# A change to a kernel

A Trainium2 kernel in Tile for eight cores. Each change is traced through the code before it is run; then its result is given, and at the end why.

## The inputs

From the reference program:

~~~python
kernel_name = 'mk_flamingo_gated_d1_seqx_r8_c8734d'
~~~

The reference program's inputs, by name, type and shape, before any split over the cores:

~~~text
x: bfloat16 [16, 128, 256]
ctx_2048: bfloat16 [16, 128, 256]
g_xattn: bfloat16 [1]
g_ffn: bfloat16 [1]
L0_xattn_theta_w: bfloat16 [64, 128]
L0_xattn_theta_b: bfloat16 [64]
L0_xattn_phi_w: bfloat16 [64, 128]
L0_xattn_phi_b: bfloat16 [64]
L0_xattn_g_w: bfloat16 [64, 128]
L0_xattn_g_b: bfloat16 [64]
L0_xattn_ln_gamma: bfloat16 [64, 256]
L0_xattn_ln_beta: bfloat16 [64, 256]
L0_xattn_out_w: bfloat16 [128, 64]
L0_xattn_out_b: bfloat16 [128]
L0_ffn_w_gate: bfloat16 [1024, 256]
L0_ffn_w_up: bfloat16 [1024, 256]
L0_ffn_w_down: bfloat16 [256, 1024]
~~~

## The kernel

This version passes the check below. Lines that stand in the diff are not repeated here, as marked.

~~~python
import concourse.tile as tile
from concourse import bass, mybir
from concourse.libnrt import PhysicalAddress, get_dma_mask_from_physical, logical_to_physical_core_id
from concourse.masks import make_identity
F32 = mybir.dt.float32
BF = mybir.dt.bfloat16
I16 = mybir.dt.int16
OP = mybir.AluOpType
ACT = mybir.ActivationFunctionType
AX = mybir.AxisListType
ET = mybir.EngineType
R = 8
ALL = [list(range(8))]
B2 = 2
EPS = 1e-5
def input_shard_spec():
    ax = ("core_a", "core_b", "hbm")
    return {
        "x": (ax, None, None),
        "ctx_2048": (ax, None, None),
        "L0_ffn_w_gate": (ax, None),
        "L0_ffn_w_up": (ax, None),
        "L0_ffn_w_down": (None, ax),
    }
def kernel(tc: tile.TileContext, ins: dict, outs: list) -> None:
    nc = tc.nc
# ... lines 27 to 32 stand in the diff
        tc.tile_pool(name="psB", bufs=1, space=bass.MemoryType.PSUM) as psB,
        tc.tile_pool(name="psX", bufs=1, space=bass.MemoryType.PSUM) as psX,
        tc.tile_pool(name="psG", bufs=4, space=bass.MemoryType.PSUM) as psG,
# ... lines 36 to 336 stand in the diff
                masks = [get_dma_mask_from_physical(phys(r), phys(0)) for r in range(R)]
                if rank == 0:
                    cc.wait_inc(recv, sum(bin(m).count("1") for m in masks[1:]), acquire=[every[:]])
                    continue
                pa0 = PhysicalAddress.from_phys(phys(0), node_id=arm.node_id_4)
                cc.remote_dma(every[:, b, rank, :], fin[:, b, :], remote_sem=recv, pid=pa0.pnc,
# ... lines 343 to 346 stand in the diff
~~~

## The check

Each version is built for the chip and then run in the instruction-level simulator with its race detector on. The run must end, and the outputs must be finite and agree with the reference within bounds. A version can fail by a data race, a semaphore race, a deadlock, NaN or inf, wrong values, a read of memory that it has not written, or a refusal by the build. The simulator fills memory that was never written with NaN and refuses most reads of bytes that still belong to an earlier tile. Tile gives a tile its slot at its first write; tiles of one tag take their slots in the order in which the code first writes them, while other ready work may be reordered; a deadlock over slots is found when the kernel is built.

## Change 1, to the kernel above

~~~diff
--- before.py
+++ after.py
@@ -27,6 +27,7 @@
     out = outs[0]
     V, S, G, T = nc.vector, nc.scalar, nc.gpsimd, nc.tensor
     row = lambda n: ins[n].rearrange("(o p) -> o p", o=1)
+    col = lambda n: ins[n].rearrange("(p o) -> p o", o=1)
     with (
         tc.tile_pool(name="sb", bufs=1) as sb,
         tc.tile_pool(name="psA", bufs=2, space=bass.MemoryType.PSUM) as psA,
@@ -36,301 +37,391 @@
     ):
         def t_(shape, dt, name):
             return sb.tile(shape, dt, name=name)
+        filed = []
+        def at(when, fn, *a, **k):
+            filed.append((when, len(filed), lambda: fn(*a, **k)))
+        P = {}
+        def psum(when, pool, tag, name, shape, dt=F32):
+            def make():
+                P[name] = pool.tile(shape, dt, tag=tag, name=name)
+            filed.append((when - 1e-4, len(filed), make))
+        def at_(when, fn):
+            filed.append((when, len(filed), fn))
         x_sb = t_([128, B2, 256], BF, "x_sb")
         ctx_sb = t_([128, B2, 256], BF, "ctx_sb")
         wtp = t_([128, 128], BF, "wtp")
-        wgu = t_([128, 2, 256], BF, "wgu")
-        wdn = t_([128, 2, 128], BF, "wdn")
+        wraw = t_([128, 3, 256], BF, "wraw")
         gw = t_([64, 128], BF, "gw")
         ow = t_([128, 64], BF, "ow")
         gam = t_([128, 256], BF, "gam")
         bet = t_([128, 256], BF, "bet")
-        brow = t_([1, 320], BF, "brow")
+        gbz = t_([128, 64], BF, "gbz")
+        bcol = t_([128, 3], BF, "bcol")
+        b3 = t_([128, 3], F32, "b3")
         gs = t_([128, 2], BF, "gs")
         ident = t_([128, 128], BF, "ident")
+        ones = t_([128, 128], BF, "ones")
+        avg = t_([128, 64], F32, "avg")
+        epst = t_([128, 1], F32, "epst")
+        k3 = {"a": t_([128, 3, 1], BF, "k3a"), "w": t_([128, 3, 1], BF, "k3w")}
+        nident, i24, ni24 = (t_([128, 128], BF, n) for n in ("nident", "i24", "ni24"))
+        g_sb = t_([128, B2, 2, 65], BF, "g_sb")
+        owT = t_([128, B2, 128], BF, "owT")
+        every = t_([128, B2, R, 256], BF, "every")
+        wT = t_([128, 768], BF, "wT")
+        wall = t_([128, R, 512], BF, "wall")
+        walld = t_([128, R, 256], BF, "walld")
+        wperm = t_([128, 768], BF, "wperm")
         make_identity(nc, ident[:])
         nc.sync.dma_start(x_sb[:], ins["x"].rearrange("b d t -> d b t"))
         nc.sync.dma_start(wtp[0:64, :], ins["L0_xattn_theta_w"][:, :])
         nc.sync.dma_start(wtp[64:128, :], ins["L0_xattn_phi_w"][:, :])
         nc.sync.dma_start(ctx_sb[:], ins["ctx_2048"].rearrange("b d t -> d b t"))
-        nc.sync.dma_start(wgu[:, 0, :], ins["L0_ffn_w_gate"][:, :])
-        nc.sync.dma_start(wgu[:, 1, :], ins["L0_ffn_w_up"][:, :])
-        nc.sync.dma_start(wdn[:], ins["L0_ffn_w_down"].rearrange("(c p) i -> p c i", p=128))
-        G.dma_start(brow[:, 0:64], row("L0_xattn_theta_b"))
-        G.dma_start(brow[:, 64:128], row("L0_xattn_phi_b"))
+        nc.sync.dma_start(wraw[:, 0, :], ins["L0_ffn_w_gate"][:, :])
+        nc.sync.dma_start(wraw[:, 1, :], ins["L0_ffn_w_up"][:, :])
+        nc.sync.dma_start(wraw[:, 2, :].rearrange("p (c i) -> p c i", c=2),
+                          ins["L0_ffn_w_down"].rearrange("(c p) i -> p c i", p=128))
+        V.memset(gbz[:], 0.0)
+        G.dma_start(bcol[0:64, 0:1], col("L0_xattn_theta_b"))
+        G.dma_start(bcol[0:64, 1:2], col("L0_xattn_phi_b"))
         G.dma_start(gw[:], ins["L0_xattn_g_w"][:, :])
-        G.dma_start(brow[:, 128:192], row("L0_xattn_g_b"))
         G.dma_start(gs[:, 0:1], ins["g_xattn"].rearrange("(p o) -> p o", o=1).to_broadcast([128, 1]))
         G.dma_start(gs[:, 1:2], ins["g_ffn"].rearrange("(p o) -> p o", o=1).to_broadcast([128, 1]))
+        G.dma_start(gbz[0:1, :], row("L0_xattn_g_b"))
         nc.sync.dma_start(ow[:], ins["L0_xattn_out_w"][:, :])
-        nc.sync.dma_start(brow[:, 192:320], row("L0_xattn_out_b"))
+        nc.sync.dma_start(bcol[:, 2:3], col("L0_xattn_out_b"))
         for h in range(2):
             nc.sync.dma_start(gam[64 * h:64 * h + 64, :], ins["L0_xattn_ln_gamma"][:, :])
             nc.sync.dma_start(bet[64 * h:64 * h + 64, :], ins["L0_xattn_ln_beta"][:, :])
         S.preload_act_table_set("natural_log_exp_and_others")
-        ones = t_([128, 512], BF, "ones")
         V.memset(ones[:], 1.0)
-        avg = t_([128, 64], F32, "avg")
         V.memset(avg[:], 1.0 / 128)
-        epst = t_([128, 1], F32, "epst")
         V.memset(epst[:], EPS)
-        k3 = {}
         for nm_, top in (("a", 1.875), ("w", 1.5)):
-            k3[nm_] = t_([128, 3, 1], BF, "k3" + nm_)
             for i, v in enumerate((0.25, top, -top)):
                 V.memset(k3[nm_][:, i, :], v)
-        g_sb = t_([128, B2, 2, 65], BF, "g_sb")
         V.memset(g_sb[:, :, :, 64:65], 1.0)
-        nident, i24, ni24 = (t_([128, 128], BF, n) for n in ("nident", "i24", "ni24"))
-        V.tensor_scalar(nident[:], ident[:], -1.0, None, OP.mult)
-        V.tensor_scalar(i24[:], ident[:], 24.0, None, OP.mult)
-        V.tensor_scalar(ni24[:], ident[:], -24.0, None, OP.mult)
-        every = t_([128, B2, R, 256], BF, "every")
-        def limits(u, nb, groups, kk, pre):
-            uf = u.rearrange("p (g j n) -> p g j n", g=groups, j=32)
-            shp = [128, groups, 32, nb]
-            c = t_(shp, BF, pre + "c")
-            t = t_(shp, BF, pre + "t")
-            m = t_([128, groups, 16, nb], BF, pre + "m")
-            lims = t_([128, 3, groups * nb], BF, pre + "lims")
-            V.tensor_scalar(c[:].bitcast(I16), uf.bitcast(I16), 0x7F80, None, OP.bitwise_and)
-            V.tensor_tensor(m[:], c[:, :, 0:16, :], c[:, :, 16:32, :], OP.max)
-            k = 8
-            while k >= 1:
-                V.tensor_tensor(m[:, :, 0:k, :], m[:, :, 0:k, :], m[:, :, k:2 * k, :], OP.max)
-                k //= 2
-            if groups == 1:
-                eb = m[:, 0, 0:1, :].to_broadcast([128, 3, nb])
-                V.tensor_tensor(lims[:], eb, k3[kk][:].to_broadcast([128, 3, nb]), OP.mult)
-            else:
-                eb = m[:, :, 0, :].unsqueeze(1).to_broadcast([128, 3, groups, nb])
-                V.tensor_tensor(lims[:].rearrange("p a (g n) -> p a g n", g=groups), eb,
-                                k3[kk][:].unsqueeze(3).to_broadcast([128, 3, groups, nb]), OP.mult)
-            lim = lambda i: lims[:, i, :].rearrange("p (g o n) -> p g o n", g=groups, o=1).to_broadcast(shp)
-            V.tensor_tensor(c[:], c[:], lim(0), OP.max)
-            V.tensor_tensor(t[:], uf, lim(1), OP.min)
-            V.tensor_tensor(t[:], t[:], lim(2), OP.max)
-            return t, c
-        flat = lambda a: a[:].rearrange("p g j n -> p (g j n)")
-        def quant(u, nb, groups, cmul, kk, pre):
-            t, c = limits(u, nb, groups, kk, pre)
-            V.tensor_scalar(c[:], c[:], cmul, None, OP.mult)
-            V.tensor_tensor(t[:], t[:], c[:], OP.add)
-            return flat(t), flat(c)
-        def qtrans(ps, tf, cf, k, j=None):
-            j = k if j is None else j
-            d = slice(k * 128, (k + 1) * 128)
-            e = slice(j * 128, (j + 1) * 128)
-            T.matmul(ps[:, d], tf[:, e], ident[:], start=True, stop=False)
-            T.matmul(ps[:, d], cf[:, e], nident[:], start=False, stop=True)
+        V.memset(owT[:], 0.0)
+        at(11.85, V.tensor_scalar, nident[:], ident[:], -1.0, None, OP.mult)
+        at(11.86, V.tensor_scalar, i24[:], ident[:], 24.0, None, OP.mult)
+        at(11.87, V.tensor_scalar, ni24[:], ident[:], -24.0, None, OP.mult)
+        class Quant:
+            def __init__(self, u, nb, groups, kk, pre):
+                self.nb, self.groups, self.kk = nb, groups, kk
+                self.uf = u.rearrange("p (g j n) -> p g j n", g=groups, j=32)
+                self.shp = [128, groups, 32, nb]
+                self.c = t_(self.shp, BF, pre + "c")
+                self.t = t_(self.shp, BF, pre + "t")
+                self.m = t_([128, groups, 16, nb], BF, pre + "m")
+                self.lims = t_([128, 3, groups * nb], BF, pre + "lims")
+                self.tf = self.t[:].rearrange("p g j n -> p (g j n)")
+                self.cf = self.c[:].rearrange("p g j n -> p (g j n)")
+            def lim(self, i):
+                return self.lims[:, i, :].rearrange("p (g o n) -> p g o n", g=self.groups, o=1).to_broadcast(self.shp)
+            def mask(self):
+                V.tensor_scalar(self.c[:].bitcast(I16), self.uf.bitcast(I16), 0x7F80, None, OP.bitwise_and)
+            def tree(self, k):
+                c, m = self.c, self.m
+                if k == 16:
+                    V.tensor_tensor(m[:], c[:, :, 0:16, :], c[:, :, 16:32, :], OP.max)
+                else:
+                    V.tensor_tensor(m[:, :, 0:k, :], m[:, :, 0:k, :], m[:, :, k:2 * k, :], OP.max)
+            def limits(self):
+                g, nb, k = self.groups, self.nb, k3[self.kk]
+                if g == 1:
+                    eb = self.m[:, 0, 0:1, :].to_broadcast([128, 3, nb])
+                    V.tensor_tensor(self.lims[:], eb, k[:].to_broadcast([128, 3, nb]), OP.mult)
+                else:
+                    eb = self.m[:, :, 0, :].unsqueeze(1).to_broadcast([128, 3, g, nb])
+                    V.tensor_tensor(self.lims[:].rearrange("p a (g n) -> p a g n", g=g), eb,
+                                    k[:].unsqueeze(3).to_broadcast([128, 3, g, nb]), OP.mult)
+            def cmax(self):
+                V.tensor_tensor(self.c[:], self.c[:], self.lim(0), OP.max)
+            def tmin(self):
+                V.tensor_tensor(self.t[:], self.uf, self.lim(1), OP.min)
+            def tmax(self):
+                V.tensor_tensor(self.t[:], self.t[:], self.lim(2), OP.max)
+            def cmul(self, f):
+                V.tensor_scalar(self.c[:], self.c[:], f, None, OP.mult)
+            def add(self):
+                V.tensor_tensor(self.t[:], self.t[:], self.c[:], OP.add)
+            def small(self, times):
+                at_(times[0], self.mask)
+                for k, w in zip((16, 8, 4, 2, 1), times[1:6]):
+                    at(w, self.tree, k)
+                at_(times[6], self.limits)
+        K4 = [slice(k * 128, (k + 1) * 128) for k in range(4)]
         st = t_([128, B2, 6], F32, "st")
         mv = t_([128, B2, 2], F32, "mv")
         rs = t_([128, B2], F32, "rs")
-        for b in range(B2):
-            V.bn_stats(st[:, b, :], x_sb[:, b, :])
-        for b in range(B2):
-            V.bn_aggr(mv[:, b, :], st[:, b, :])
-        S.activation(rs[:], mv[:, :, 1], ACT.Ln, bias=epst[:])
-        S.activation(rs[:], rs[:], ACT.Exp, scale=-0.5)
         xn = t_([128, B2, 256], BF, "xn")
         for b in range(B2):
-            V.tensor_scalar(xn[:, b, :], x_sb[:, b, :], mv[:, b, 0:1], rs[:, b:b + 1], OP.subtract, OP.mult)
-        aw = psA.tile([128, 512], BF, tag="A", name="aw")
-        T.transpose(aw[:, 0:128], wtp[:], ident[:])
-        T.transpose(aw[:, 128:192], gw[:], ident[0:64, 0:64])
+            at(11.0, V.bn_stats, st[:, b, :], x_sb[:, b, :])
+        for b in range(B2):
+            at(11.7, V.bn_aggr, mv[:, b, :], st[:, b, :])
+        at(12.0, S.activation, rs[:], mv[:, :, 1], ACT.Ln, bias=epst[:])
+        at(12.3, S.activation, rs[:], rs[:], ACT.Exp, scale=-0.5)
+        for b in range(B2):
+            at(12.5 + .1 * b, V.tensor_scalar, xn[:, b, :], x_sb[:, b, :], mv[:, b, 0:1], rs[:, b:b + 1],
+               OP.subtract, OP.mult)
+        at(12.8, V.tensor_copy, b3[0:64, 0:2], bcol[0:64, 0:2])
         wA = t_([128, 192], BF, "wA")
-        S.activation(wA[:, 0:128], aw[:, 0:128], ACT.Copy)
-        S.activation(wA[:, 128:192], aw[:, 128:192], ACT.Copy)
-        thp = psG.tile([64, 512], F32, tag="G", name="thp")
-        T.matmul(thp[:], wA[:, 0:64], ctx_sb[:].rearrange("p b t -> p (b t)"), start=True, stop=False)
-        T.matmul(thp[:], brow[:, 0:64], ones[0:1, :], start=False, stop=True)
+        psum(12.2, psA, "A", "aw", [128, 512], BF)
+        at_(12.2, lambda: T.transpose(P["aw"][:, 0:128], wtp[:], ident[:]))
+        at_(12.4, lambda: S.activation(wA[:, 0:128], P["aw"][:, 0:128], ACT.Copy))
         theta = t_([64, B2, 256], BF, "theta")
-        S.activation(theta[:].rearrange("p b t -> p (b t)"), thp[:], ACT.Copy)
-        php = psG.tile([64, B2, 256], F32, tag="G", name="php")
         phi = t_([64, B2, 256], BF, "phi")
-        gp = psA.tile([128, B2, 2, 64], F32, tag="A", name="gp")
-        for b in range(B2):
-            T.matmul(php[:, b, :], wA[:, 64:128], xn[:, b, :], start=True, stop=False)
-            T.matmul(php[:, b, :], brow[:, 64:128], ones[0:1, 0:256], start=False, stop=True)
-        S.activation(phi[:, 0, :], php[:, 0, :], ACT.Copy)
-        V.tensor_copy(phi[:, 1, :], php[:, 1, :])
-        for b in range(B2):
+        psum(12.65, psG, "G", "thp", [64, 512])
+        at_(12.65, lambda: T.matmul(P["thp"][:], wA[:, 0:64], ctx_sb[:].rearrange("p b t -> p (b t)"),
+                                    start=True, stop=True))
+        at_(13.2, lambda: S.activation(theta[:].rearrange("p b t -> p (b t)"), P["thp"][:], ACT.Identity,
+                                       bias=b3[0:64, 0:1]))
+        psum(13.15, psG, "G", "php", [64, B2, 256])
+        for b in range(B2):
+            at_(13.15 + .2 * b, lambda b=b: T.matmul(P["php"][:, b, :], wA[:, 64:128], xn[:, b, :],
+                                                     start=True, stop=True))
+        at_(13.45, lambda: V.tensor_scalar(phi[:, 0, :], P["php"][:, 0, :], b3[0:64, 1:2], None, OP.add))
+        at_(13.8, lambda: S.activation(phi[:, 1, :], P["php"][:, 1, :], ACT.Identity, bias=b3[0:64, 1:2]))
+        at_(13.6, lambda: T.transpose(P["aw"][:, 128:192], gw[:], ident[0:64, 0:64]))
+        at_(14.2, lambda: S.activation(wA[:, 128:192], P["aw"][:, 128:192], ACT.Copy))
+        for b in range(B2):
+            psum(14.0 + .4 * b, psG, "G", f"sc{b}", [128, 2, 256])
             for k in range(2):
-                T.matmul(gp[:, b, k, :], xn[:, b, k * 128:(k + 1) * 128], wA[:, 128:192], start=True, stop=False)
-                T.matmul(gp[:, b, k, :], ones[0:1, 0:128], brow[:, 128:192], start=False, stop=True)
-        S.activation(g_sb[:, :, :, 0:64], gp[:], ACT.Copy)
+                at_(14.0 + .4 * b, lambda b=b, k=k: T.matmul(P[f"sc{b}"][:, k, :], theta[:, b, k * 128:(k + 1) * 128],
+                                                             phi[:, b, :], start=True, stop=True))
+        psum(15.1, psA, "A", "gp", [128, B2, 2, 64])
+        def gproj(b, k):
+            T.matmul(P["gp"][:, b, k, :], xn[:, b, k * 128:(k + 1) * 128], wA[:, 128:192], start=True, stop=False)
+            T.matmul(P["gp"][:, b, k, :], ones[:], gbz[:], start=False, stop=True)
+        for b in range(B2):
+            for k in range(2):
+                at(15.1, gproj, b, k)
+        at_(15.45, lambda: S.activation(g_sb[:, :, :, 0:64], P["gp"][:], ACT.Copy))
         nm = t_([128, B2, 2], F32, "nm")
         dg = t_([128, B2, 2, 128], BF, "dg")
         pT = t_([128, B2, 2, 256], BF, "pT")
-        tx = psA.tile([128, B2, 2, 65], F32, tag="A", name="tx")
-        scs = []
-        for b in range(B2):
-            sc = psG.tile([128, 2, 256], F32, tag="G", name="sc")
-            for k in range(2):
-                T.matmul(sc[:, k, :], theta[:, b, k * 128:(k + 1) * 128], phi[:, b, :], start=True, stop=True)
-            scs.append(sc)
         rsum = t_([128, B2, 2, 1], F32, "rsum")
         txn = t_([128, B2, 2, 64], BF, "txn")
         st2 = t_([128, B2, 6], F32, "st2")
-        for b in range(B2):
-            V.tensor_reduce(nm[:, b, :], scs[b][:], AX.X, OP.max, negate=True)
-            V.tensor_scalar(dg[:, b, 0, :], ident[:], nm[:, b, 0:1], None, OP.mult)
-            S.activation(dg[:, b, 1, :], ident[:], ACT.Copy, scale=nm[:, b, 1:2])
-            sT = psG.tile([128, 2, 256], F32, tag="G", name="sT")
-            for k in range(2):
-                T.matmul(sT[:, k, :], phi[:, b, k * 128:(k + 1) * 128], theta[:, b, :], start=True, stop=False)
-                for m in range(2):
-                    T.matmul(sT[:, k, m * 128:(m + 1) * 128], ones[:, 0:128], dg[:, b, m, :],
-                             start=False, stop=(m == 1))
-            S.activation(pT[:, b], sT[:], ACT.Exp)
+        mv2 = t_([128, B2, 2], F32, "mv2")
+        def sbase(b, k):
+            T.matmul(P[f"sT{b}"][:, k, :], phi[:, b, k * 128:(k + 1) * 128], theta[:, b, :], start=True, stop=False)
+        def sdiag(b, k):
+            for m in range(2):
+                T.matmul(P[f"sT{b}"][:, k, m * 128:(m + 1) * 128], ones[:], dg[:, b, m, :],
+                         start=False, stop=(m == 1))
+        def txmm(b):
             for m in range(2):
                 for k in range(2):
-                    T.matmul(tx[:, b, m, :], pT[:, b, k, m * 128:(m + 1) * 128], g_sb[:, b, k, :],
+                    T.matmul(P["tx"][:, b, m, :], pT[:, b, k, m * 128:(m + 1) * 128], g_sb[:, b, k, :],
                              start=(k == 0), stop=(k == 1))
-        txs = psA.tile([128, 256], F32, tag="A", name="txs")
-        mv2 = t_([128, B2, 2], F32, "mv2")
-        av = psB.tile([128, 2], F32, tag="B", name="av")
-        for b in range(B2):
-            V.reciprocal(rsum[:, b], tx[:, b, :, 64:65])
-            V.tensor_tensor(txn[:, b], tx[:, b, :, 0:64], rsum[:, b].to_broadcast([128, 2, 64]), OP.mult)
-            V.bn_stats(st2[:, b, :], txn[:, b].rearrange("p m l -> p (m l)"))
-            V.bn_aggr(mv2[:, b, :], st2[:, b, :])
-            V.scalar_tensor_tensor(mv2[:, b, 1:2], mv2[:, b, 0:1], mv2[:, b, 0:1], mv2[:, b, 1:2], OP.mult, OP.add)
+        psum(16.55, psA, "A", "tx", [128, B2, 2, 65])
+        psum(17.3, psA, "A", "txs", [128, 256])
+        psum(18.0, psB, "B", "av", [128, 2])
+        for b, (o, o2) in enumerate(((0, 0), (.85, .8))):
+            at_(14.5 + .8 * b, lambda b=b: V.tensor_reduce(nm[:, b, :], P[f"sc{b}"][:], AX.X, OP.max, negate=True))
+            at_(15.2 + o, lambda b=b: V.tensor_scalar(dg[:, b, 0, :], ident[:], nm[:, b, 0:1], None, OP.mult))
+            at_(15.2 + o, lambda b=b: S.activation(dg[:, b, 1, :], ident[:], ACT.Copy, scale=nm[:, b, 1:2]))
+            psum(14.85 + .9 * b, psG, "G", f"sT{b}", [128, 2, 256])
+            at(14.85 + .9 * b, sbase, b, 0)
+            at(15.5 + o, sdiag, b, 0)
+            at(15.51 + o, sbase, b, 1)
+            at(15.52 + o, sdiag, b, 1)
+            at_(16.0 + o, lambda b=b: S.activation(pT[:, b], P[f"sT{b}"][:], ACT.Exp))
+            at(16.55 + o, txmm, b)
+            at_(16.95 + o, lambda b=b: V.reciprocal(rsum[:, b], P["tx"][:, b, :, 64:65]))
+            at_(16.96 + o, lambda b=b: V.tensor_tensor(txn[:, b], P["tx"][:, b, :, 0:64],
+                                                       rsum[:, b].to_broadcast([128, 2, 64]), OP.mult))
+            at_(17.3 + o, lambda b=b: V.bn_stats(st2[:, b, :], txn[:, b].rearrange("p m l -> p (m l)")))
+            at_(17.6 + o2, lambda b=b: V.bn_aggr(mv2[:, b, :], st2[:, b, :]))
+            at_(17.8 + o2, lambda b=b: V.scalar_tensor_tensor(mv2[:, b, 1:2], mv2[:, b, 0:1], mv2[:, b, 0:1],
+                                                              mv2[:, b, 1:2], OP.mult, OP.add))
             for m in range(2):
-                T.matmul(txs[64 * b:64 * b + 64, m * 128:(m + 1) * 128], txn[:, b, m, :], ident[:],
-                         start=True, stop=True)
-            T.matmul(av[64 * b:64 * b + 64, :], avg[:], mv2[:, b, :], start=True, stop=True)
+                at_(17.35 + o, lambda b=b, m=m: T.matmul(P["txs"][64 * b:64 * b + 64, m * 128:(m + 1) * 128],
+                                                         txn[:, b, m, :], ident[:], start=True, stop=True))
+            at_(18.05 + o, lambda b=b: T.matmul(P["av"][64 * b:64 * b + 64, :], avg[:], mv2[:, b, :],
+                                                start=True, stop=True))
         avs = t_([128, 2], F32, "avs")
-        V.tensor_copy(avs[:], av[:])
         nvr = t_([128, 1], F32, "nvr")
-        V.scalar_tensor_tensor(nvr[:], avs[:, 0:1], avs[:, 0:1], avs[:, 1:2], OP.mult, OP.subtract)
         r2 = t_([128, 1], F32, "r2")
-        S.activation(r2[:], nvr[:], ACT.Ln, bias=epst[:], scale=-1.0)
-        S.activation(r2[:], r2[:], ACT.Exp, scale=-0.5)
         h1 = t_([128, 256], F32, "h1")
         h2 = t_([128, 256], BF, "h2")
-        V.scalar_tensor_tensor(h1[:], txs[:], avs[:, 0:1], gam[:], OP.subtract, OP.mult)
-        V.scalar_tensor_tensor(h2[:], h1[:], r2[:], bet[:], OP.mult, OP.add)
-        V.tensor_scalar(h2[:], h2[:], 0.0, None, OP.max)
+        at_(19.3, lambda: V.tensor_copy(avs[:], P["av"][:]))
+        at(19.4, V.scalar_tensor_tensor, nvr[:], avs[:, 0:1], avs[:, 0:1], avs[:, 1:2], OP.mult, OP.subtract)
+        at(19.7, S.activation, r2[:], nvr[:], ACT.Ln, bias=epst[:], scale=-1.0)
+        at(19.95, S.activation, r2[:], r2[:], ACT.Exp, scale=-0.5)
+        at_(19.6, lambda: V.scalar_tensor_tensor(h1[:], P["txs"][:], avs[:, 0:1], gam[:], OP.subtract, OP.mult))
+        at(20.3, V.scalar_tensor_tensor, h2[:], h1[:], r2[:], bet[:], OP.mult, OP.add)
+        at(20.8, V.tensor_scalar, h2[:], h2[:], 0.0, None, OP.max)
         th = t_([128, 2], F32, "th")
-        S.activation(th[:], gs[:], ACT.Exp, scale=2.0)
-        G.tensor_scalar(th[:], th[:], 1.0, None, OP.add)
-        V.reciprocal(th[:], th[:])
-        G.tensor_scalar(th[:], th[:], -2.0, 1.0, OP.mult, OP.add)
         thh = t_([128, 1], BF, "thh")
         thl = t_([128, 1], F32, "thl")
         thI = t_([128, 2, 128], BF, "thI")
-        tob = t_([1, 128], BF, "tob")
-        owT = t_([128, B2, 128], BF, "owT")
-        V.memset(owT[:], 0.0)
-        G.tensor_copy(thh[:], th[:, 0:1])
-        G.tensor_tensor(thl[:], th[:, 0:1], thh[:], OP.subtract)
-        G.tensor_scalar(thI[:, 0, :], ident[:], th[:, 0:1], None, OP.mult)
-        G.tensor_scalar(thI[:, 1, :], ident[:], thl[:], None, OP.mult)
-        G.tensor_scalar(tob[:], brow[:, 192:320], th[0:1, 0:1], None, OP.mult)
-        owp = psB.tile([128, 128], BF, tag="B", name="owp")
+        tob = t_([128, 1], F32, "tob")
+        at(15.0, S.activation, th[:], gs[:], ACT.Exp, scale=2.0)
+        at(15.1, G.tensor_scalar, th[:], th[:], 1.0, None, OP.add)
+        at(15.95, V.reciprocal, th[:], th[:])
+        at(16.2, G.tensor_scalar, th[:], th[:], -2.0, 1.0, OP.mult, OP.add)
+        at(16.3, G.tensor_copy, thh[:], th[:, 0:1])
+        at(16.4, G.tensor_tensor, thl[:], th[:, 0:1], thh[:], OP.subtract)
+        at(16.5, G.tensor_scalar, thI[:, 0, :], ident[:], th[:, 0:1], None, OP.mult)
+        at(16.6, G.tensor_scalar, thI[:, 1, :], ident[:], thl[:], None, OP.mult)
+        at(16.7, G.tensor_tensor, tob[:], th[:, 0:1], bcol[:, 2:3], OP.mult)
+        psum(17.1, psB, "B", "owp", [128, 128], BF)
         for h in range(2):
-            T.transpose(owp[64 * h:64 * h + 64, :], ow[:], ident[:])
+            at_(17.1, lambda h=h: T.transpose(P["owp"][64 * h:64 * h + 64, :], ow[:], ident[:]))
         for b in range(B2):
             o_ = slice(64 * b, 64 * b + 64)
-            S.activation(owT[o_, b, :], owp[o_, :], ACT.Copy, scale=th[o_, 0:1])
-        x1 = psX.tile([128, B2, 256], F32, tag="X", name="x1")
-        for b in range(B2):
-            T.matmul(x1[:, b, :], ident[:], x_sb[:, b, :], start=True, stop=False)
+            at_(17.5, lambda b=b, o_=o_: S.activation(owT[o_, b, :], P["owp"][o_, :], ACT.Copy, scale=th[o_, 0:1]))
+        for b in range(B2):
+            o = (18.5, 19.45)[b]
+            psum(o, (psX, psB)[b], "XB"[b], f"x1{b}", [128, 256])
+            at_(o, lambda b=b: T.matmul(P[f"x1{b}"][:], ident[:], x_sb[:, b, :], start=True, stop=False))
             for i in range(2):
-                T.matmul(x1[:, b, :], thI[:, i, :], ctx_sb[:, b, :], start=False, stop=False)
-            T.matmul(x1[:, b, :], tob[:], ones[0:1, 0:256], start=False, stop=False)
-            T.matmul(x1[:, b, :], owT[:, b, :], h2[:], start=False, stop=True)
-        wT = t_([128, 768], BF, "wT")
-        wall = t_([128, R, 512], BF, "wall")
-        walld = t_([128, R, 256], BF, "walld")
-        wperm = t_([128, 768], BF, "wperm")
-        G.tensor_copy(wperm[:, 0:512].rearrange("p (m j n) -> p m j n", m=2, j=32),
-                      wgu[:].rearrange("p m (n j) -> p m j n", j=32))
-        G.tensor_copy(wperm[:, 512:768].rearrange("p (m j n) -> p m j n", m=2, j=32),
-                      wdn[:].rearrange("p m (n j) -> p m j n", j=32))
-        G.memset(every[:].rearrange("p b r t -> p (b r t)").bitcast(F32), 0.0)
-        tg_, cg_ = quant(wperm[:, 0:512], 8, 2, 96.0, "w", "wg")
-        td_, cd_ = quant(wperm[:, 512:768], 4, 2, 96.0, "w", "wd")
-        ps = psA.tile([128, 512], F32, tag="A", name="wps")
+                at_(o, lambda b=b, i=i: T.matmul(P[f"x1{b}"][:], thI[:, i, :], ctx_sb[:, b, :],
+                                                 start=False, stop=False))
+            at_(21.0, lambda b=b: T.matmul(P[f"x1{b}"][:], owT[:, b, :], h2[:], start=False, stop=True))
+        at(13.2, G.tensor_copy, wperm[:, 0:512].rearrange("p (m j n) -> p m j n", m=2, j=32),
+           wraw[:, 0:2, :].rearrange("p m (n j) -> p m j n", j=32))
+        at(14.2, G.tensor_copy, wperm[:, 512:768].rearrange("p (j n c) -> p c j n", j=32, c=2),
+           wraw[:, 2, :].rearrange("p (c n j) -> p c j n", j=32, c=2))
+        at(17.0, G.memset, every[:].rearrange("p b r t -> p (b r t)").bitcast(F32), 0.0)
+        wq = Quant(wperm[:], 8, 3, "w", "wq")
+        wq.small((15.15, 15.9, 16.2, 16.3, 16.4, 16.5, 16.6))
+        at_(17.1, wq.cmax)
+        at(17.9, wq.cmul, 96.0)
+        at_(17.35, wq.tmin)
+        at_(18.7, wq.tmax)
+        at_(19.2, wq.add)
+        psum(19.9, psG, "G", "wps", [128, 512])
+        psum(20.6, psG, "G", "wps2", [128, 512])
+        down = lambda a, c: a[:, 512:768].rearrange("p (x c) -> p c x", c=2)[:, c]
+        def wtrans(ps, k, ta, ca):
+            T.matmul(P[ps][:, K4[k]], ta, ident[:], start=True, stop=False)
+            T.matmul(P[ps][:, K4[k]], ca, nident[:], start=False, stop=True)
         for k in range(4):
-            qtrans(ps, tg_, cg_, k)
-        S.activation(wT[:, 0:512].rearrange("p (m j n) -> p m j n", m=4, j=32),
-                     ps[:].rearrange("p (m n j) -> p m j n", m=4, j=32), ACT.Copy)
-        ps = psB.tile([128, 512], F32, tag="B", name="wps2")
+            at(19.9, wtrans, "wps", k, wq.tf[:, K4[k]], wq.cf[:, K4[k]])
         for k in range(2):
-            qtrans(ps, td_, cd_, k)
-        S.activation(wT[:, 512:768], ps[:, 0:256], ACT.Copy)
-        cctx = tc.collective(replica_groups=ALL, shared_outs=[wall[:], walld[:], every[:]], sems=4)
-        cc = cctx.__enter__()
-        sg, sd, sf0, sf1 = cc.sems
-        ig = cc.remote_dma_broadcast_einops(wall[:], wT[:, 0:512], remote_sem=sg, repeat="R p f -> S p R f")
-        id_ = cc.remote_dma_broadcast_einops(walld[:], wT[:, 512:768], remote_sem=sd, repeat="R p f -> S p R f")
-        cc.wait_inc(sg, ig, acquire=[wall[:]])
-        cc.wait_inc(sd, id_, acquire=[walld[:]])
+            at(20.6, wtrans, "wps2", k, down(wq.tf, k), down(wq.cf, k))
+        at_(20.6, lambda: S.activation(wT[:, 0:512].rearrange("p (m j n) -> p m j n", m=4, j=32),
+                                       P["wps"][:].rearrange("p (m n j) -> p m j n", m=4, j=32), ACT.Copy))
+        at_(21.0, lambda: S.activation(wT[:, 512:768], P["wps2"][:, 0:256], ACT.Copy))
+        C = {}
+        def share():
+            C["ctx"] = tc.collective(replica_groups=ALL, shared_outs=[wall[:], walld[:], every[:]], sems=4)
+            cc = C["cc"] = C["ctx"].__enter__()
+            sg, sd = cc.sems[0:2]
+            ig = cc.remote_dma_broadcast_einops(wall[:], wT[:, 0:512], remote_sem=sg, repeat="R p f -> S p R f")
+            id_ = cc.remote_dma_broadcast_einops(walld[:], wT[:, 512:768], remote_sem=sd, repeat="R p f -> S p R f")
+            cc.wait_inc(sg, ig, acquire=[wall[:]])
+            cc.wait_inc(sd, id_, acquire=[walld[:]])
+        at_(21.4, share)
         fin = t_([128, B2, 256], BF, "fin")
+        x1d = t_([128, B2, 256], F32, "x1d")
         st3 = t_([128, B2, 6], F32, "st3")
         mv3 = t_([128, B2, 2], F32, "mv3")
         r3 = t_([128, B2], F32, "r3")
-        for b in range(B2):
-            V.bn_stats(st3[:, b, :], x1[:, b, :])
-            V.bn_aggr(mv3[:, b, :], st3[:, b, :])
-            S.activation(r3[:, b:b + 1], mv3[:, b, 1:2], ACT.Ln, bias=epst[:])
-            S.activation(r3[:, b:b + 1], r3[:, b:b + 1], ACT.Exp, scale=-0.5)
+        nmr = t_([128, 1], F32, "nmr")
+        for b in range(B2):
+            at_(21.4, lambda b=b: V.bn_stats(st3[:, b, :], P[f"x1{b}"][:]))
+            at(21.7 + .2 * b, V.bn_aggr, mv3[:, b, :], st3[:, b, :])
+            at(21.9 + .2 * b, S.activation, r3[:, b:b + 1], mv3[:, b, 1:2], ACT.Ln, bias=epst[:])
+            at(21.95 + .2 * b, S.activation, r3[:, b:b + 1], r3[:, b:b + 1], ACT.Exp, scale=-0.5)
+        xq = [t_([128, 256], BF, f"xq{b}") for b in range(B2)]
+        pj = lambda a: a.rearrange("p (j n) -> p j n", j=32)
+        pn = lambda a: a.rearrange("p (n j) -> p j n", j=32)
+        at_(22.4, lambda: V.tensor_scalar(pj(xq[0][:]), pn(P["x10"][:]), mv3[:, 0, 0:1], r3[:, 0:1],
+                                          OP.subtract, OP.mult))
+        at(22.35, V.scalar_tensor_tensor, nmr[:], mv3[:, 1, 0:1], -1.0, r3[:, 1:2], OP.mult, OP.mult)
+        at_(22.6, lambda: S.activation(pj(xq[1][:]), pn(P["x11"][:]), ACT.Identity, bias=nmr[:],
+                                       scale=r3[:, 1:2]))
         junk = t_([128, 1], F32, "junk")
-        S.activation(junk[:], r3[:, 1:2], ACT.Silu)
-        xqTs = []
-        for b in range(B2):
-            n = f"b{b}"
-            xq = t_([128, 256], BF, n + "xq")
-            V.tensor_scalar(xq[:].rearrange("p (j n) -> p j n", j=32), x1[:, b, :].rearrange("p (n j) -> p j n", j=32),
-                            mv3[:, b, 0:1], r3[:, b:b + 1], OP.subtract, OP.mult)
-            tf, cf = quant(xq[:], 8, 1, 24.0, "a", n + "q")
-            qT = psA.tile([128, 256], F32, tag="A", name="qT")
+        at(22.8, S.activation, junk[:], r3[:, 1:2], ACT.Silu)
+        for b in range(B2):
+            at_(23.0, lambda b=b: S.activation(x1d[:, b, :], P[f"x1{b}"][:], ACT.Identity, bias=tob[:]))
+        xqT = [t_([128, 256], BF, f"xqT{b}") for b in range(B2)]
+        qx = [Quant(xq[b][:], 8, 1, "a", f"q{b}") for b in range(B2)]
+        for b, q in enumerate(qx):
+            q.small([22.9 + .25 * i + .4 * b for i in range(7)])
+            o = 24.65 + b
+            at_(o, q.cmax)
+            at_(o + .1, q.tmin)
+            at(o + .3, q.cmul, 24.0)
+            at_(o + .4, q.tmax)
+            at_(o + .5, q.add)
+            o = 25.5 + .9 * b
+            psum(o, psA, "A", f"qT{b}", [128, 256])
             for k in range(2):
-                qtrans(qT, tf, cf, k)
-            xqT = t_([128, 256], BF, n + "xqT")
-            S.activation(xqT[:], qT[:], ACT.Copy)
-            xqTs.append(xqT)
-        dn = psB.tile([128, B2, 256], F32, tag="B", name="dn")
-        for b in range(B2):
-            xqT = xqTs[b]
-            for hh in range(2):
-                n = f"b{b}h{hh}"
-                gg = psG.tile([128, 512], F32, tag="G", name="gg")
-                uu = psG.tile([128, 512], F32, tag="G", name="uu")
-                for (dst, off) in ((gg, 0), (uu, 256)):
-                    for k in range(2):
-                        T.matmul(dst[:], xqT[:, k * 128:(k + 1) * 128],
-                                 wall[:, hh * 4:(hh + 1) * 4, off + k * 128:off + (k + 1) * 128],
-                                 start=(k == 0), stop=(k == 1))
-                sl_ = t_([128, 512], BF, n + "sl")
-                up_ = t_([128, 512], BF, n + "up")
-                u_ = t_([128, 512], BF, n + "u")
-                S.activation(sl_[:], gg[:], ACT.Silu)
-                S.activation(up_[:], uu[:], ACT.Copy)
-                V.tensor_tensor(u_[:], sl_[:], up_[:], OP.mult)
-                t, c = limits(u_[:], 4, 4, "a", n + "i")
-                tf, cf = flat(t), flat(c)
-                cT = psA.tile([128, 512], F32, tag="A", name="cT")
-                tT = psA.tile([128, 512], F32, tag="A", name="tT")
-                cs, ts = t_([128, 512], BF, n + "cs"), t_([128, 512], BF, n + "ts")
-                ks = [slice(k * 128, (k + 1) * 128) for k in range(4)]
-                for d in ks:
-                    T.matmul(cT[:, d], cf[:, d], ni24[:], start=True, stop=True)
-                for d in ks:
-                    T.matmul(tT[:, d], cf[:, d], i24[:], start=True, stop=False)
-                    T.matmul(tT[:, d], tf[:, d], ident[:], start=False, stop=True)
-                S.activation(cs[:], cT[:], ACT.Copy)
-                S.activation(ts[:], tT[:], ACT.Copy)
-                for i, src in enumerate((cs, ts)):
-                    for k, d in enumerate(ks):
-                        T.matmul(dn[:, b, :], src[:, d], walld[:, hh * 4 + k, :],
-                                 start=(hh == 0 and i == 0 and k == 0), stop=(hh == 1 and i == 1 and k == 3))
-            d1 = t_([128, 256], F32, f"d1{b}")
-            S.activation(d1[:], dn[:, b, :], ACT.Copy, scale=th[:, 1:2])
-            V.tensor_tensor(fin[:, b, :], d1[:], x1[:, b, :], OP.add)
-            recv = (sf0, sf1)[b]
+                at(o, wtrans, f"qT{b}", k, q.tf[:, K4[k]], q.cf[:, K4[k]])
+            at_(o + .4, lambda b=b: S.activation(xqT[b][:], P[f"qT{b}"][:], ACT.Copy))
+        dnames = ("gg", "uu")
+        sl = [t_([128, 512], BF, f"sl{i}") for i in range(4)]
+        up = [t_([128, 512], BF, f"up{i}") for i in range(4)]
+        uA, uB, uC = t_([128, 512], BF, "uA"), t_([128, 1024], BF, "uB"), t_([128, 512], BF, "uC")
+        ud = [uA[:], uB[:, 0:512], uB[:, 512:1024], uC[:]]
+        def gate_up(i, which):
+            b, hh = divmod(i, 2)
+            for k in range(2):
+                T.matmul(P[f"{dnames[which]}{i}"][:], xqT[b][:, k * 128:(k + 1) * 128],
+                         wall[:, hh * 4:(hh + 1) * 4, which * 256 + k * 128:which * 256 + (k + 1) * 128],
+                         start=(k == 0), stop=(k == 1))
+        tg = (26.2, 27.9, 29.6, 31.3)
+        tm = (28.2, 30.0, 31.5, 33.2)
+        for i in range(4):
+            for w in range(2):
+                psum(tg[i] + .85 * w, psG, "G", f"{dnames[w]}{i}", [128, 512])
+                at(tg[i] + .85 * w, gate_up, i, w)
+            at_(tg[i] + 1.0, lambda i=i: S.activation(sl[i][:], P[f"gg{i}"][:], ACT.Silu))
+            at_(tg[i] + 1.8, lambda i=i: S.activation(up[i][:], P[f"uu{i}"][:], ACT.Copy))
+            at(tm[i], V.tensor_tensor, ud[i], sl[i][:], up[i][:], OP.mult)
+        QA, QB, QC = Quant(uA[:], 4, 4, "a", "iA"), Quant(uB[:], 4, 8, "a", "iB"), Quant(uC[:], 4, 4, "a", "iC")
+        QA.small((28.5, 28.7, 28.9, 29.1, 29.3, 29.5, 29.7))
+        at_(29.9, QA.cmax)
+        at_(30.2, QA.tmin)
+        at_(30.6, QA.tmax)
+        QB.small((31.6, 31.9, 32.3, 32.7, 32.9, 33.1, 33.3))
+        at_(33.5, QB.cmax)
+        at_(34.1, QB.tmin)
+        at_(34.7, QB.tmax)
+        QC.small((33.25, 33.35, 33.55, 33.65, 34.15, 34.2, 34.8))
+        at_(35.3, QC.cmax)
+        at_(35.6, QC.tmin)
+        at_(35.9, QC.tmax)
+        psum(30.5, psB, "B", "dn0", [128, 256])
+        psum(30.5, psX, "X", "dn1", [128, 256])
+        cs = [t_([128, 512], BF, f"cs{i}") for i in range(4)]
+        ts = [t_([128, 512], BF, f"ts{i}") for i in range(4)]
+        src = [(QA, 0), (QB, 0), (QB, 512), (QC, 0)]
+        def ctrans(i):
+            q, o = src[i]
+            for d in K4:
+                T.matmul(P[f"cT{i}"][:, d], q.cf[:, o + d.start:o + d.stop], ni24[:], start=True, stop=True)
+        def ttrans(i):
+            q, o = src[i]
+            for d in K4:
+                e = slice(o + d.start, o + d.stop)
+                T.matmul(P[f"tT{i}"][:, d], q.cf[:, e], i24[:], start=True, stop=False)
+                T.matmul(P[f"tT{i}"][:, d], q.tf[:, e], ident[:], start=False, stop=True)
+        def dmm(i, s_, last):
+            b, hh = divmod(i, 2)
+            for k, d in enumerate(K4):
+                T.matmul(P[f"dn{b}"][:], s_[i][:, d], walld[:, hh * 4 + k, :],
+                         start=(hh == 0 and not last and k == 0), stop=(hh == 1 and last and k == 3))
+        tc_ = (30.4, 34.0, 34.5, 35.7)
+        tt_ = (31.0, 35.2, 35.7, 36.3)
+        for i in range(4):
+            psum(tc_[i], psA, "A", f"cT{i}", [128, 512])
+            at(tc_[i], ctrans, i)
+            at_(tc_[i] + .45, lambda i=i: S.activation(cs[i][:], P[f"cT{i}"][:], ACT.Copy))
+            psum(tt_[i], psA, "A", f"tT{i}", [128, 512])
+            at(tt_[i], ttrans, i)
+            at_(tt_[i] + .45, lambda i=i: S.activation(ts[i][:], P[f"tT{i}"][:], ACT.Copy))
+            at(tt_[i] + .5, dmm, i, cs, False)
+            at(tt_[i] + .95, dmm, i, ts, True)
+        def finish(b):
+            V.scalar_tensor_tensor(fin[:, b, :], P[f"dn{b}"][:], th[:, 1:2], x1d[:, b, :], OP.mult, OP.add)
+            cc = C["cc"]
+            recv = cc.sems[2 + b]
             for arm in tc.SwitchCoreId([ET.Pool], n=128):
                 rank = arm.logical % R
                 phys = lambda r: logical_to_physical_core_id(arm.logical - rank + r, arm.node_id_4)
@@ -343,4 +434,10 @@
                               routing_id=pa0.rid, dma_engine_mask=masks[rank])
             nc.sync.dma_start(out[b:b + 1, :, :].rearrange("n o t -> o n t"), fin[:, b:b + 1, :])
             nc.sync.dma_start(out[b + 2:16:2, :, :].rearrange("n o t -> o n t"), every[:, b, 1:R, :])
-        cctx.__exit__(None, None, None)
+        at(37.1, finish, 0)
+        at(37.7, finish, 1)
+        filed.sort(key=lambda f: f[:2])
+        with tc.manual_schedule(engines={ET.PE, ET.DVE, ET.Activation, ET.Pool}):
+            for _, _, fn in filed:
+                fn()
+        C["ctx"].__exit__(None, None, None)
~~~

### Trace

1. The diff, hunk by hunk.
 - Hunk 1 adds the helper `col`.
 - Hunk 2, frame: `at`, `at_` and `psum` file closures in `filed`, replayed sorted by time and index.
 - Hunk 2, SBUF: `wgu`/`wdn` become `wraw`; `brow` becomes `bcol`, `gbz`, `b3`; `ones` shrinks to [128,128]; `limits`/`quant` become `Quant`.
 - Hunk 2, PSUM: `x1` splits into `x10` (psX, tag X) and `x11` (psB, tag B); `dn` into `dn0` (B) and `dn1` (X).
 - Hunk 2, rest: biases move into `ACT.Identity` or vector adds, `tob` becomes a column added in `x1d`, and the collective is entered in `share`, its sems 2 and 3 used in `finish`.
 - Hunk 3 files `finish`, sorts, replays under `tc.manual_schedule`, and exits the collective.

2. Constants. `bcol[0:64, 0:1]`, `bcol[0:64, 1:2]` and `bcol[:, 2:3]` are written by DMA. `V.tensor_copy, b3[0:64, 0:2], bcol[0:64, 0:2]` reads only the written half. Is `bcol[64:128, 0:2]` ever read? No; `tob` reads column 2, full height, and `b3` is read as `b3[0:64, ...]`. `gbz` is zeroed over all 128 rows, then row 0 is loaded; both are traced in that order on one tile. `ones[:]` times `gbz` over K=128 gives the bias on every output partition, as K=1 did. Theta and phi have channels on partitions, so the [64,1] bias is the same sum.

3. Opening replay: bn_stats 11.0, bn_aggr 11.7, Ln 12.0, Exp 12.3, xn 12.5 and 12.6, `b3` 12.8. `aw` transpose 12.2, `wA[:, 0:128]` 12.4, `thp` 12.65, `php` 13.15 and 13.35, theta 13.2, phi 13.45 and 13.8, gw transpose 13.6, its copy 14.2. `sc0` 14.0 and `sc1` 14.4 follow phi. `gp` at 15.1 follows 14.2. Each read follows its writer.

4. Attention: `nm` 14.5 and 15.3, `dg` 15.2 and 16.05, `sbase(b,0)` 14.85 and 15.75, `sdiag(b,0)` 15.5 and 16.35. Does splitting base from diagonal damage accumulation? The Trainium skill's PSUM page says a starting matmul clears written-bits over its whole bank in its quadrants. The second start in `sT0` is `sbase(0,1)` at 15.51, after `sdiag(0,0)` at 15.5; its own diagonal comes at 15.52. Between 14.85 and 15.5 other starts go to other tiles (`gp`), hence other banks. Matmuls start and complete in program order, so the group is whole. For b=1 the times are 15.75, 16.35, 16.36, 16.37: the same order.

5. Then `pT` 16.0 and 16.85, `g_sb` 15.45, `txmm` 16.55 and 17.4, `txn` 16.96 and 17.81, `txs` 17.35 and 18.2. For b=1, `st2` 18.15, aggr 18.4, variance fix 18.6, `av` 18.9. `avs` 19.3, `nvr` 19.4, `h1` 19.6, `r2` 19.7 and 19.95, `h2` 20.3 and 20.8. `txmm(1)` starts in the bank holding b=0 data after that is read or not; a start clears bits, not data.

6. Gates: Exp 15.0, Pool add 15.1, reciprocal 15.95, Pool 16.2, `thI` 16.5 and 16.6, `tob` 16.7 (SBUF operands), `owp` 17.1, `owT` 17.5. `x10` opens 18.5, `x11` 19.45, both close at 21.0 with `h2`. Dropping `tob` before `bn_stats` shifts each channel by a constant; mean subtraction cancels it and variance is unchanged. It returns in `x1d` at 23.0 through `bias=tob[:]`. The residual is whole.

7. Weights. `wperm[:, 512:768]` is laid out (j n c), so with nb=8 the innermost eight are (n,c), and each max runs over j=32, as before. `down` takes stride 2, giving 128 elements in (j n) order for each c, the old order. `Quant` sizes: 3*32*8=768. Times: Pool copies 13.2 and 14.2, mask 15.15, tree 15.9 to 16.5, limits 16.6, cmax 17.1, tmin 17.35, cmul 17.9, tmax 18.7, add 19.2, `wps` 19.9, `wps2` 20.6, `wT` 20.6 and 21.0, share 21.4. `cmul` comes after `cmax` and before `add`. No early read.

8. Slots, tag G (4), first writes: thp, php, sc0, sc1, sT0, sT1, wps, wps2, gg0, uu0, gg1, uu1, gg2, uu2, gg3, uu3. Does a first write precede the last access of the tile four back? sT0 14.85 against thp 13.2; sT1 15.75 against php 13.8; wps 19.9 against 14.5; wps2 20.6 against 15.3; gg2 29.6 against 27.2; uu2 30.45 against 28.0; gg3 31.3 against 28.9; uu3 32.15 against 29.7. None does.

9. Tag A (2): aw, gp, tx, txs, qT0, qT1, cT0, tT0, cT1, cT2, tT1, tT2, cT3, tT3. tx 16.55 against aw 14.2; txs 17.35 against gp 15.45; qT0 25.5 against tx 17.81; qT1 26.4 against txs 19.6; cT2 34.5 against tT0 31.45; tT1 35.2 against cT1 34.45. At 35.7 the lower index, tT2, goes first and takes cT2's slot (last read 34.95); cT3 takes tT1's (35.65). tT3 36.3 needs a read at 36.15. Tight, but ordered.

10. Tag B: owp (last 17.5), av (18.05 to 19.3), x11 (19.45 to 23.0), dn0 (31.5). Tag X: x10 (18.5 to 23.0), dn1 (36.2). Could the fixed engine orders deadlock? Every data and slot dependency points backwards in the one sorted list, so no cycle forms.

11. Activations. r3 is complete at 22.15, nmr 22.35, xq0 22.4, xq1 22.6. nmr = -mean*r3, so Identity gives (x-mean)*r3. q0 runs 22.9 to 24.4, then 24.65 to 25.15, qT0 25.5; q1 23.3 to 24.8, then 25.65 to 26.15, qT1 26.4. xqT 25.9 and 26.8 precede gate_up 26.2 and 29.6.

12. `ud`: products 28.2, 30.0, 31.5, 33.2. QA masks 28.5; QB 31.6, after both halves; QC 33.25. QB has 8*32*4=1024, offset 512 being group 4, the i=2 half. cT reads follow cmax: 30.4 after 29.9; 34.0 and 34.5 after 33.5; 35.7 after 35.3. tT follows tmax: 31.0 after 30.6; 35.2 and 35.7 after 34.7; 36.3 after 35.9.

13. `dn0`: 31.5, 31.95, 35.7, 36.15; `dn1`: 36.2, 36.65, 36.8, 37.25. One start and one stop each, separate banks. cs3 36.15 precedes 36.8; ts3 36.75 precedes 37.25. `finish` at 37.1 follows `dn0` and at 37.7 `dn1`, each with one PSUM operand.

14. Cross-core. Does the fixed Pool order stall? Pool work before 21.4 needs nothing remote; after `share` only `finish` uses Pool, and other ranks send without waiting for rank 0's receive. `every` is zeroed at 17.0, before rank 0's broadcast at 21.4, and peers send only after their waits for all weights. `cc.sems[0:2]` and `cc.sems[2 + b]` are the four old semaphores with the same counts. The collective is entered inside `manual_schedule` and exited after it; the printed lines do not decide how the builder takes that.

15. Weighing. No fault is found. The riskiest new access is the tT2/cT3 tie at 35.7 in two slots, closed by `at_(tt_[i] + .45, ...)` reading tT1 at 35.65 and by the index in the sort key. The remaining doubt is the builder's treatment of the interleaved contexts and slightly altered rounding in `xq1`. A pass is forecast.

Verdict before the run: it passes the check (chance of passing: 86 in 100).

### Result

The version passed the check.

## Why change 1 passed

A near version read memory that it had not written, or went out of bounds:

~~~text
concourse.bass_interp.WorkerFailure: Worker process crashed during simulation: 1 (exit code 1), 2 (exit code 1), 3 (exit code 1), 4 (exit code 1), 5 (exit code 1), 6 (exit code 1), 7 (exit code 1), 8 (exit code 1)
Worker 1 raised RuntimeError: Attempt to read data for sbuf tensor up2_226 (id: 87) accessed memory that's uninitialized
(The other workers' errors are in this exception's `raised`, and on stderr.)
~~~

From that version to this one:

~~~diff
--- before.py
+++ after.py
@@ -367,5 +367,5 @@
                          start=(k == 0), stop=(k == 1))
         tg = (26.2, 27.9, 29.6, 31.3)
-        tm = (28.2, 30.0, 31.2, 32.6)
+        tm = (28.2, 30.0, 31.5, 33.2)
         for i in range(4):
             for w in range(2):
@@ -384,5 +384,5 @@
         at_(34.1, QB.tmin)
         at_(34.7, QB.tmax)
-        QC.small((32.8, 33.0, 33.2, 33.4, 33.6, 34.2, 34.8))
+        QC.small((33.25, 33.35, 33.55, 33.65, 34.15, 34.2, 34.8))
         at_(35.3, QC.cmax)
         at_(35.6, QC.tmin)
~~~

The easiest break is a filed read sorted ahead of its writer. `filed.sort(key=lambda f: f[:2])` turns each `when` into trace order, so an instruction with too early a time is traced before the write it needs. The rule comes from the code: a consumer's time must exceed its producer's, or equal it with the consumer filed later, since the key is time and then filing index.

The gate product `at(tm[i], V.tensor_tensor, ud[i], sl[i][:], up[i][:], OP.mult)` needs `up[i]`, written at `tg[i] + 1.8`: 28.0, 29.7, 31.4, 33.1. `sl[i]` is written earlier, at `tg[i] + 1.0`. With `tm = (28.2, 30.0, 31.5, 33.2)` every product follows, by 0.2, 0.3, 0.1 and 0.1.

In the near version `tm[2]` is 31.2, before 31.4, so the product read `up2` with nothing yet written. The message names that tensor: `sbuf tensor up2_226` "accessed memory that's uninitialized". Its `tm[3]`, 32.6 against 33.1, had the same fault on `up3`; the run stopped before showing it (not run).

The second hunk follows: with the last product at 33.2, `QC.small` must start later. The old 32.8 would read `uC` unwritten; 33.25 does not. The other tight places, such as two slots of tag A serving `tT2` and `cT3` at 35.7, also hold by their times.

On a chip. No chip run of this version is shown, and a pass in the simulator leaves that open.

The trace in hindsight. The forecast was right. Step 12 decided it, but only in part: it lists "products 28.2, 30.0, 31.5, 33.2" and checks their readers, without setting them beside the `up` writes at 28.0, 29.7, 31.4 and 33.1. Step 8 has the first two of those times, used for slots only. Step 15 named the tag A tie as riskiest; the near run shows that the 0.1 margins of products 2 and 3 were the place to look.

Step 14 left open how the builder takes a collective entered inside `manual_schedule` and exited after it; the pass settles that for build and simulator, along with the rounding doubt in step 15.

To carry over. Where instructions are filed with times and replayed in sorted order, compare each consumer's time with every operand's writer, here `tm[i]` against `tg[i] + 1.8`, as well as with its own readers.
